# A change to a kernel

A Trainium2 kernel in raw Bass. Each change is traced through the code before it is run; then its result is given, and at the end why.

## The inputs

From the reference program:

~~~python
kernel_name = 'mk_decoder_preln_d2_seqx_r2_93de48'
~~~

The reference program's inputs, by name, type and shape:

~~~text
x: float32 [2, 2048, 512]
ctx_1024: float32 [2, 77, 512]
mask_BxSxS2_ff1: float32 [2, 2048, 77]
L0_attn_Wq: float32 [512, 512]
L0_attn_bq: float32 [512]
L0_attn_Wk: float32 [512, 512]
L0_attn_bk: float32 [512]
L0_attn_Wv: float32 [512, 512]
L0_attn_bv: float32 [512]
L0_xattn_Wq: float32 [512, 512]
L0_xattn_bq: float32 [512]
L0_xattn_Wk: float32 [512, 512]
L0_xattn_bk: float32 [512]
L0_xattn_Wv: float32 [512, 512]
L0_xattn_bv: float32 [512]
L0_ffn_qweights: int32 [6, 512, 512]
L0_ffn_scales: float32 [6, 512, 32]
L0_ffn_biases: float32 [6, 512]
L0_ffn_lora_a: float32 [6, 32, 512]
L0_ffn_lora_b: float32 [6, 512, 32]
L0_ffn_ln_gamma: float32 [3, 512]
L0_ffn_ln_beta: float32 [3, 512]
L1_attn_Wq: float32 [512, 512]
L1_attn_bq: float32 [512]
L1_attn_Wk: float32 [512, 512]
L1_attn_bk: float32 [512]
L1_attn_Wv: float32 [512, 512]
L1_attn_bv: float32 [512]
L1_attn_k_kernel: float32 [512, 1024]
L1_attn_k_D: float32 [512]
L1_attn_ssm_kernel: float32 [512, 1024]
L1_attn_D: float32 [512]
L1_attn_Wo: float32 [512, 512]
L1_attn_bo: float32 [512]
L1_xattn_Wq: float32 [512, 512]
L1_xattn_Wk: float32 [512, 512]
L1_xattn_Wv: float32 [512, 512]
L1_xattn_Wo: float32 [512, 512]
L1_ffn_gate_kernel: float32 [512, 64]
L1_ffn_w0: float32 [64, 512, 1024]
L1_ffn_w1: float32 [64, 512, 1024]
L1_ffn_wo: float32 [64, 1024, 512]
~~~

## The kernel

This version passes the check below. Parts that the changes do not touch are left out, as marked.

~~~python
import numpy as np
import concourse.bass as bass
from concourse import mybir
from contextlib import ExitStack
F32 = mybir.dt.float32
I32 = mybir.dt.int32
U32 = mybir.dt.uint32
ALU = mybir.AluOpType
ACT = mybir.ActivationFunctionType
AX = mybir.AxisListType
P = 128
B, S, D = 2, 2048, 512
N = B * S
# ... lines 14 to 23 left out
    def __init__(self, st, name, per, unit=1, lead=1):
        self.sem = st.sem(name)
        self.per, self.unit, self.lead = per, unit, lead
# ... lines 27 to 41 left out
    def sb(self, name, shape, dt=F32):
        return self.ctx.enter_context(self.nc.sbuf_tensor(f"{self.name}_{name}", shape, dt, side=self.side))
# ... lines 44 to 50 left out
    def count(self, name, per, unit=1, lead=1):
# ... lines 52 to 71 left out
def over_whole(eng, n, first, main):
    first()
# ... lines 74 to 83 left out
class Front:
    def __init__(self, st, ps, bank, src, x=None, xn=None, xT=None, norm=True, x_in=None):
        self.st, self.src, self.norm = st, src, norm
# ... lines 87 to 89 left out
        self.bank, self.ps = bank, ps
# ... lines 91 to 147 left out
    def turn(self, pe, c, p, ident, nb=2):
# ... lines 149 to 156 left out
        bank = self.ps[:, self.bank + j % nb, :]
# ... lines 158 to 164 left out
    def keep_tile(self, act, c, p, j, nb=2):
        act.wait_ge(*self.tp_done(c, j + 1))
        act.activation(self.xT[:, p, :, j * P:(j + 1) * P],
                       self.ps[:, self.bank + j % nb, :].rearrange("p (k t) -> p k t", k=KD),
                       ACT.Copy).then_inc(self.xT_done.sem, 1)
def stage_attention(nc, x_in, x_out, ident_d, tri_d, wqT, wkT, wv, bq, bk, bv):
    NJ = S // P
    with Stage(nc, "at") as st:
        ps = st.banks()
# ... lines 174 to 245 left out
        after = lambda b, g, it: b * NW + WIDE.index((g, it)) + 1
        def wide_after(j):
            if j < 4:
                return range(4 * j, 4 * j + 4)
            mine = [n for n, (g, _) in enumerate(WIDE) if g == j // 4 - 1]
# ... lines 251 to 267 left out
        def _(sp):
# ... lines 269 to 285 left out
            sp.dma_start(bqT[:, :], bq.rearrange("(k p) -> p k", p=P), allow_slow_non_contiguous=True).then_inc(consts_in, 16)
# ... lines 287 to 420 left out
        def _(act):
            def keep(c):
                for j in range(TJ):
                    act.wait_ge(x_mm, part(c, j))
                    t = (c % CB) * TJ + j
                    act.activation(xT[:, :, t * P:(t + 1) * P], ps[:, j % 2, :].rearrange("p (k t) -> p k t", k=KD), ACT.Copy).then_inc(xT_done, 1)
# ... lines 427 to 434 left out
            for m in range(KD):
                act.wait_ge(m_mm, m + 1)
                act.activation(m_w[:, m, :], ps[:, 4 + m, :], ACT.Copy).then_inc(m_set, 1)
# ... lines 438 to 459 left out
        def _(pe):
            def turn(c):
# ... lines 462 to 510 left out
            turn(0)
            pe.wait_ge(m_set, KD)
            pe.wait_ge(u_set, 3)
            for b in range(B):
                for ci in range(1, CB):
                    turn(b * CB + ci)
# ... lines 517 to 536 left out
                if b + 1 < B:
                    turn((b + 1) * CB)
                for n in wide_after(NJ):
                    wide(b, n)
def pick(t, b):
# ... lines 542 to 546 left out
    return v.rearrange(f"p o {' '.join(rest)} -> p (o {rest[0]}) {' '.join(rest[1:])}")
# ... lines 548 to 554 left out
def open_cross(nc, tag, side, x_in, ident_d, ctxT_d, wq, wk, wv, bq=None, bk=None, bv=None, edge=False):
    st = Stage(nc, tag, side)
    st.y = st.sb("y", [P, 2, TJ, D]) if edge else None
    st.tail = st.sem("tail")
    st.ident = st.sb("ident", [P, P])
    st.ctxT = st.sb("ctxT", [P, KD, B * SK])
    st.wk = st.sb("wk", [P, KD, D])
    st.wv = st.sb("wv", [P, KD, D])
    st.wq = st.sb("wq", [P, KD, D])
    st.x = st.sb("x", [P, XR, TJ, D])
    st.bias = st.sb("bias", [P, 3, KD])
    st.bvB = st.sb("bvB", [SK, D])
    st.ident_in = st.sem("ident_in")
    st.c_ld = st.sem("c_ld")
    st.k_ld = [st.sem(f"k_ld{k}") for k in range(KD)]
    st.v_ld = st.sem("v_ld")
    st.b_ld = st.sem("b_ld")
    st.q_in = st.sem("q_in")
    st.x_ld = [st.sem(f"x_ld{r}") for r in range(XR)]
    def early(sp):
# ... lines 575 to 580 left out
        if bq is not None:
            sp.dma_start(st.bias[:, 1, :], bk.rearrange("(k p) -> p k", p=P), allow_slow_non_contiguous=True).then_inc(st.b_ld, 16)
            sp.dma_start(st.bvB[:, :], bv.rearrange("(o n) -> o n", o=1).to_broadcast([SK, D])).then_inc(st.b_ld, 16)
            sp.dma_start(st.bias[:, 0, :], bq.rearrange("(k p) -> p k", p=P), allow_slow_non_contiguous=True).then_inc(st.b_ld, 16)
        sp.dma_start(st.wq[:, :, :], weight_view(wq)).then_inc(st.q_in, 16)
    st.early = early
    return st
def stage_cross(nc, st, ahead, nxt, x_in, x_out, mask_d, biased=False, wo=None, xn_out=None):
    HB = H // 2
    U = 2 * TJ
    G = NC * U
# ... lines 592 to 595 left out
    scale = 1.0 / float(np.sqrt(HD))
# ... lines 597 to 599 left out
    with st:
        ps = st.banks()
# ... lines 602 to 641 left out
        v_set = st.sem("v_set")
# ... lines 643 to 682 left out
        for g in range(-U, END):
# ... lines 684 to 687 left out
            for c in range(NC):
                for t in range(TJ):
                    if turn_step(c, t) == g:
                        side.append(("turn", c * TJ + t))
# ... lines 692 to 698 left out
        def freed(events, n):
# ... lines 700 to 702 left out
            return {"turn": xT_done, "q": q_done, "out": y_done}[kind], i + 1
        side_at = {e: n for n, e in enumerate(side)}
        wide_at = {e: n for n, e in enumerate(wide)}
# ... lines 706 to 804 left out
        def _(dve):
# ... lines 806 to 892 left out
            for b in range(B):
                dve.wait_ge(kv_mm, KD + b + 1)
                if biased:
                    dve.wait_ge(b_ld, 48)
                    dve.tensor_tensor(v_s[:, b], ps[0:SK, 6 + b, :], bvB[:, :], ALU.add).then_inc(v_set, 1)
                else:
                    dve.tensor_copy(v_s[:, b], ps[0:SK, 6 + b, :]).then_inc(v_set, 1)
# ... lines 900 to 937 left out
        def _(act):
            def keep(c, t):
# ... lines 940 to 942 left out
                act.activation(xT[:, c % 2, :, t * P:(t + 1) * P], ps[:, 5, :].rearrange("p (k t) -> p k t", k=KD), ACT.Copy).then_inc(xT_done, 1)
            def keep_q(c, m):
# ... lines 945 to 950 left out
                else:
                    i = act.activation(qT[:, c % 2, m, :], bank, ACT.Copy, scale=scale)
                i.then_inc(q_done, 1)
            def keep_row(T):
# ... lines 955 to 957 left out
                act.activation(rxT[:, T % 4].rearrange("p k t -> p (k t)"), ps[:, 5, :], ACT.Copy).then_inc(nxt.xT_done, 1)
            def keep_logits(k):
# ... lines 960 to 963 left out
                act.activation(nxt.lg[:, c % 2, t:t + 2, :].rearrange("p t e -> p (t e)"), ps[:, 5, 0:2 * NE], ACT.Copy).then_inc(nxt.lg_done, 1)
            def keep_ranks(c):
# ... lines 966 to 968 left out
                act.activation(rk[:, :], ps[:, 5, 0:(TJ + 1) * NE], ACT.Copy).then_inc(rank_kept, 1)
# ... lines 970 to 972 left out
            for m in range(KD):
                act.wait_ge(kv_mm, m + 1)
                for h in range(4):
                    q = slice(h * HD, (h + 1) * HD)
# ... lines 977 to 980 left out
                    else:
                        i = act.activation(dst, src, ACT.Copy)
                i.then_inc(k_set, 1)
            if biased:
                act.activation(bias[:, 2, :], bias[:, 0, :], ACT.Copy, scale=scale).then_inc(bias_set, 1)
# ... lines 986 to 990 left out
            for g in range(END if onward else G + LV):
                v = g - LV
                if 0 <= v < G:
# ... lines 994 to 997 left out
                    act.activation(oT[:, T % 2, 2 * half:2 * half + 2, :].rearrange("p k t -> p (k t)"), ps[:, 4, 0:2 * P], ACT.Copy).then_inc(o_done, 1)
                v = g - LT
                if 0 <= v < G:
# ... lines 1001 to 1003 left out
                    act.activation(pT[:, v % 2].rearrange("s (b h) t -> s b h t", b=2),
                                   ps[0:SK, 2:4, :].rearrange("s b (h t) -> s b h t", h=4), ACT.Copy).then_inc(pT_done, 1)
# ... lines 1006 to 1026 left out
        def _(pe):
            def turn(c, t):
                n = side_at["turn", c * TJ + t]
# ... lines 1030 to 1044 left out
            def score(g):
# ... lines 1046 to 1053 left out
                for mm in range(2):
                    m = 2 * half + mm
                    for o in range(2):
                        rows = slice(o * P // 2, (o + 1) * P // 2)
                        i = pe.matmul(ps[:, o, mm * 2 * SK:(mm + 1) * 2 * SK], qT[rows, c % 2, m, j * P:(j + 1) * P], kblk[rows, c // CB, m, :],
# ... lines 1059 to 1125 left out
            for t in range(TJ):
                turn(0, t)
            pe.wait_ge(q_in, 16)
            pe.wait_ge(v_set, B)
# ... lines 1130 to 1135 left out
            for g in range(END if onward else G + LO + 1):
# ... lines 1137 to 1146 left out
                for c in range(1, NC):
                    for t in range(TJ):
                        if turn_step(c, t) == g:
                            turn(c, t)
# ... lines 1151 to 1160 left out
def open_ffn(nc, side, x_in, ident_d, qw, scT, la, lbT):
    R = la.shape[1]
    st = Stage(nc, "ff", side)
    st.R = R
    st.ident = st.sb("ident", [P, P])
    st.tail = st.sem("tail")
    st.x = st.sb("x", [P, 2, TJ, D])
    st.qi = st.sb("qi", [P, KD, D], I32)
    st.sc = st.sb("sc", [P, KD, D])
    st.la = st.sb("la", [KD * R, 2, P])
    st.lb = st.sb("lb", [KD * R, 2, D])
    st.ident_in = st.sem("ident_in")
    st.x_in = [st.sem("x_in0"), st.sem("x_in1")]
    st.q_in = st.sem("q_in")
    st.lora_in = st.sem("lora_in")
    def load_w(sp, b, i):
# ... lines 1177 to 1180 left out
        if i == 0:
            for k in range(KD):
                rows = slice(k * R, (k + 1) * R)
                sp.dma_start(st.la[rows], la[2 * b:2 * b + 2, :, k * P:(k + 1) * P].rearrange("i r d -> r i d")).then_inc(st.lora_in, 16)
                sp.dma_start(st.lb[rows], lbT[2 * b:2 * b + 2].rearrange("i r d -> r i d")).then_inc(st.lora_in, 16)
# ... lines 1186 to 1189 left out
    st.load_w, st.early = load_w, early
    return st
def stage_ffn(nc, st, nxt, x_in, x_out, bias, gamma, beta):
# ... lines 1193 to 1198 left out
    with st:
        ps = st.banks()
# ... lines 1201 to 1264 left out
        unit_at = {u: g for g, u in enumerate(units)}
# ... lines 1266 to 1272 left out
        for n, (b, i, k) in enumerate(QUARTERS):
# ... lines 1274 to 1296 left out
        def rows(s, u=None):
            c = s % NC
            return slice(c * CH, (c + 1) * CH) if u is None else slice(c * CH + u * P, c * CH + (u + 1) * P)
        lora_bank = lambda n: n if n < KD else side_bank(("l", n))
        lo, hi = slice(0, HW), slice(HW, D)
# ... lines 1302 to 1366 left out
        def _(pool):
# ... lines 1368 to 1391 left out
            def mix_rows(s, tb):
# ... lines 1393 to 1400 left out
                a11, a12 = hT[:, 0:HK, rows(s, tb)], hT[:, HK:KD, rows(s, tb)]
                a21, a22 = hT[:, 0:HK, rows(s, tb + 2)], hT[:, HK:KD, rows(s, tb + 2)]
# ... lines 1403 to 1454 left out
        def _(dve):
# ... lines 1456 to 1564 left out
            def places(g):
# ... lines 1566 to 1568 left out
                first = rows(s).start
                return [hT[:, tb + 2 * r, first + h * HW:first + (h + 1) * HW] for r in range(2) for h in range(2)]
# ... lines 1571 to 1638 left out
        def _(act):
# ... lines 1640 to 1653 left out
            def keep(c, j):
                act.wait_ge(x_mm, part(c, j))
                act.activation(hT[:, :, rows(c, j)], ps[:, side_bank(("x", c, j)), :].rearrange("p (k t) -> p k t", k=KD), ACT.Copy).then_inc(hT_set, 1)
# ... lines 1657 to 1689 left out
        def _(pe):
# ... lines 1691 to 1694 left out
            def turn(c, j):
# ... lines 1696 to 1706 left out
            def lora(n):
                b, i, k = QUARTERS[n]
                span = slice(k * st.R, (k + 1) * st.R)
# ... lines 1710 to 1713 left out
            def product(bank, lhs, rhs, first):
                for k in range(HK):
                    i = pe.matmul(bank[:, 0:HW], lhs[:, k], rhs[:, k], start=first and k == 0, stop=k == HK - 1, skip_group_check=not first)
                return i
            def operands(g):
                kind, s, tb = units[g]
                v = w[:, s // NC % 2, kind]
                mine, next_ = slice(tb * P, (tb + 1) * P), slice(HW + tb * P, HW + (tb + 1) * P)
                if kind == FIRST:
                    h = lambda k, u: hT[:, k:k + HK, rows(s, u)]
# ... lines 1724 to 1755 left out
            def side_work(g, slot):
                kind, s, tb = units[g]
                if kind == FIRST:
# ... lines 1759 to 1764 left out
                    if slot == 2 - tb and s == 0:
                        for j in (2 * tb, 2 * tb + 1):
                            turn(1, j)
# ... lines 1768 to 1770 left out
                else:
                    if slot == 1 - tb and s + 2 < NC:
                        for j in (2 * tb, 2 * tb + 1):
                            turn(s + 2, j)
# ... lines 1775 to 1829 left out
            def whole(g):
# ... lines 1831 to 1836 left out
                for i in range(2):
# ... lines 1838 to 1842 left out
                    for k in range(KD):
                        o = pe.matmul(bank[:, k * P:(k + 1) * P], hT[:, k, rows(s, u)], ident[:, :], start=False, stop=k == KD - 1)
# ... lines 1845 to 1853 left out
            for j in range(TJ):
                turn(0, j)
# ... lines 1856 to 1864 left out
    st = Stage(nc, tag, side)
    st.tail = st.sem("tail")
    st.ident = st.sb("ident", [P, P])
    st.x0 = st.sb("x0", [P, TJ, D])
    st.ident_in = st.sem("ident_in")
    st.x_in = [st.sem("x_in0"), st.sem("x_in1")]
# ... lines 1871 to 1873 left out
    st.early = early
    return st
def stage_project(nc, st, nxt, x_in, outs, ws, biases):
# ... lines 1877 to 1884 left out
    with st:
        ps = st.banks()
# ... lines 1887 to 1905 left out
        low = lambda n: slice(n * NPC, (n + 1) * NPC)
        high = lambda n: slice(NH + n * NPC, NH + (n + 1) * NPC)
# ... lines 1908 to 2052 left out
        def _(pe):
# ... lines 2054 to 2056 left out
            def product(bank, lhs, rhs, first):
                for k in range(HK):
                    i = pe.matmul(bank[:, 0:NPC], lhs[:, k], rhs[:, k], start=first and k == 0, stop=k == HK - 1, skip_group_check=not first)
                return i
            def rows(c, tb, right, lower):
# ... lines 2062 to 2065 left out
            def p4(g):
# ... lines 2067 to 2070 left out
                product(ps[:, g % 2], rows(c, tb, 1, 1), t_s[:, T4, :, low(n)], False).then_inc(p4_mm, 1)
            f.turn(pe, 0, 0, ident)
            pe.wait_ge(wl_in, 32)
            for g in range(W):
# ... lines 2075 to 2081 left out
                product(a, rows(c, tb, 0, 0), wl[:, 0:HK, low(n)], True).then_inc(p1_mm, 1)
# ... lines 2083 to 2086 left out
                product(b, rows(c, tb, 1, 0), wl[:, HK:, low(n)], True).then_inc(p2_mm, 1)
# ... lines 2088 to 2092 left out
                if g >= 2:
                    pe.wait_ge(c12_done, g - 1)
                pe.wait_ge(s_done, 4 * c + 1)
                product(e, mixed(c, tb, S1), t_s[:, T1, :, low(n)], True).then_inc(p5_mm, 1)
                if u == UC - 1 and c + 1 < NC:
                    f.turn_tile(pe, c + 1, 1 - c % 2, 2, ident)
                if g == 0:
                    pe.wait_ge(t_done, 2)
                pe.wait_ge(c11_set, g + 1)
                pe.wait_ge(s_done, 4 * c + 2)
                product(a, mixed(c, tb, S2), t_s[:, T2, :, low(n)], False).then_inc(p6_mm, 1)
                if u == UC - 1 and c + 1 < NC:
                    f.turn_tile(pe, c + 1, 1 - c % 2, 3, ident)
                pe.wait_ge(c22_set, g + 1)
                pe.wait_ge(s_done, 4 * c + 3)
                product(e, mixed(c, tb, S4), wh[:, HK:, low(n)], False).then_inc(p3_mm, 1)
                if g == 0:
                    pe.wait_ge(t_done, 3)
                pe.wait_ge(c12_set, g + 1)
# ... lines 2112 to 2119 stand in the diff
    t = np.arange(RT)
    lo = P // RES
# ... lines 2122 to 2143 stand in the diff
    return v.rearrange("(p i) (h d) -> p i h d", i=UN, d=CW)[:, :, hh, :]
# ... lines 2145 to 2152 stand in the diff
    st.gain_in = st.sem("gain_in")
    st.tab_in = [st.sem(n) for n in ("split_in", "fwd_in", "inv_in", "join_in")]
    st.x_in = [st.sem("x_in0"), st.sem("x_in1")]
    def early(sp):
        sp.dma_start(st.xin[:, 0], half_rows(kkT, 0)).then_inc(st.x_in[0], 16)
        for i, v in enumerate((kd, dd)):
            sp.dma_start(st.gain[:, :, i, :], v.rearrange("(o h d) -> o h d", o=1, h=D // CW)).then_inc(st.gain_in, 16)
# ... lines 2160 to 2166 stand in the diff
def stage_conv(nc, st, k_in, v_in, kv_d, y_out, kkT, ssT):
    NH = D // CW
    steps = []
    for hh in range(NH):
        for conv in range(2):
            steps.append((hh, conv, None, None))
            steps += [(hh, conv, b, s) for b in range(B) for s in range(2)]
    NST = len(steps)
    is_seg = [b is not None for _, _, b, _ in steps]
    seg_of = [sum(is_seg[:n]) for n in range(NST)]
    hat_of = [n - seg_of[n] for n in range(NST)]
    step_of = [n for n in range(NST) if is_seg[n]]
    split, fwd, inv, join, gain, xin = st.split, st.fwd, st.inv, st.join, st.gain, st.xin
    gain_in, x_in = st.gain_in, st.x_in
    with st:
        ps = st.banks()
# ... lines 2183 to 2189 stand in the diff
        y = st.sb("y", [P, 2, 2, 512])
        v1 = st.sb("v1", [P, 2, 4, CW])
        vt = st.sb("vt", [P, 2, 2, UN, CW])
        v_in_s = [st.sem(f"v_in{p}") for p in range(3)]
        stored = [st.sem(f"stored{p}") for p in range(3)]
        tapped = st.sem("tapped")
        aux_mm = st.sem("aux_mm")
        aux_act = st.sem("aux_act")
        aux_dve = st.sem("aux_dve")
        gt_in = [[st.sem(f"gt_in{p}{q}") for q in range(2)] for p in range(2)]
        z_mm = st.sem("z_mm")
        hat_set = st.sem("hat_set")
        z0_set = st.sem("z0_set")
        zp_done = st.sem("zp_done")
        m_done = st.sem("m_done")
        y_done = st.sem("y_done")
        v_mm = st.sem("v_mm")
        v_set = st.sem("v_set")
        vt_in = [[st.sem(f"vt_in{p}{q}") for q in range(4)] for p in range(2)]
        block = st.ctx.enter_context(nc.Block())
        units = [("split", 0, u) for u in range(8)]
        slot_units = {}
        for n in range(NST + 1):
            for q in range(4):
                mine = []
                if q < 2 and n + 1 < NST:
                    mine = [("split", n + 1, 4 * q + u) for u in range(4)]
                if q >= 2 and n and is_seg[n - 1]:
                    mine = [("join", n - 1, 2 * (q - 2) + u) for u in range(2)]
                slot_units[n, q] = range(len(units), len(units) + len(mine))
                units += mine
        unit_at = {u: a for a, u in enumerate(units)}
        by_dve = [kind == "join" and steps[n][1] == 0 for kind, n, _ in units]
        def taken(a):
            sem = aux_dve if by_dve[a] else aux_act
            return sem, sum(1 for e in by_dve[:a + 1] if e == by_dve[a])
        def group(n, q):
            return 4 * n + q + 1
        def seg_group(n, q):
            return 4 * seg_of[n] + q + 1
        def hat_group(n, q):
            return 4 * hat_of[n] + q + 1
        def zero_group(n, q):
            return 4 * sum(1 for i in range(n) if steps[i][3] == 0) + q + 1
        def one_group(n, q):
            return 4 * sum(1 for i in range(n) if steps[i][3] == 1) + q + 1
        def z_free(n, q):
            if not is_seg[n]:
                return [(hat_set, 2 * hat_group(n, q))]
# ... lines 2239 to 2245 stand in the diff
        def seg_rows(t, n):
            hh, _, b, s = steps[n]
            first = b * S + s * (S // 2)
            return half_rows(t[first:first + S // 2, :], hh)
        @block.sync
        def _(sp):
            def load_x(n):
                hh, conv, b, s = steps[n]
                if n >= 2:
                    sp.wait_ge(aux_mm, unit_at["split", n - 2, 7] + 1)
                    st.plain(sp)
                if b is None:
                    src = half_rows((kkT, ssT)[conv], hh)
                elif conv == 0:
                    src = seg_rows(k_in, n)
                else:
                    e = seg_of[n] - 4
                    sp.wait_ge(stored[e % 3], 16 * (e // 3 + 1))
                    st.plain(sp)
                    src = seg_rows(kv_d, n)
                sp.dma_start(xin[:, n % 2], src).then_inc(x_in[n % 2], 16)
            def load_v(n):
                e = seg_of[n]
                if e >= 3:
                    sp.wait_ge(stored[e % 3], 16 * (e // 3))
                    st.plain(sp)
                sp.dma_start(vb[:, e % 3], seg_rows(v_in, n)).then_inc(v_in_s[e % 3], 16)
            def spread(n, q):
                if n >= 2:
                    sp.wait_ge(z_mm, group(n - 2, 2 * q + 1))
                    st.plain(sp)
                sp.wait_ge(*taken(unit_at["split", n, 4 * q + 3]))
                st.plain(sp)
                for r in range(8):
                    sp.dma_start(gt[:, n % 2, 8 * q + r, :], g1[16 * r:16 * r + 16, q]).then_inc(gt_in[n % 2][q], 16)
            def gather(n, q):
                e = seg_of[n]
# ... lines 2283 to 2289 stand in the diff
                    sp.dma_start(vt[16 * r:16 * r + 16, e % 2, q // 2], v1[:, q % 2, a, :]).then_inc(vt_in[e % 2][q], 16)
            def store(n):
                e = seg_of[n]
                sp.wait_ge(*taken(unit_at["join", n, 3]))
                st.plain(sp)
                dst = kv_d if steps[n][1] == 0 else y_out
                sp.dma_start(seg_rows(dst, n), vb[:, e % 3]).then_inc(stored[e % 3], 16)
            spread(0, 0)
            spread(0, 1)
            for n in range(NST + 1):
                for q in range(4):
                    if slot_back(n, q):
                        gather(*slot_back(n, q))
                    if q == 0 and n < NST and is_seg[n] and steps[n][1] == 0:
                        load_v(n)
                    if q == 0 and n + 2 < NST and n == 0:
                        load_x(2)
                    if q == 2 and n + 3 < NST:
# ... lines 2308 to 2316 left out
        def _(act):
            def take(a):
# ... lines 2319 to 2323 left out
                if kind == "split":
                    if n and u % 4 == 0:
                        prior = n - 1
                        act.wait_ge(gt_in[prior % 2][u // 4], 128 * (prior // 2 + 1))
                    act.activation(g1[:, u // 4, 2 * (u % 4):2 * (u % 4) + 2, :].rearrange("p i d -> p (i d)"), bank, ACT.Copy).then_inc(aux_act, 1)
                else:
                    e = seg_of[n]
                    if e >= 3 and u == 0:
                        act.wait_ge(stored[e % 3], 16 * (e // 3))
                    act.activation(vb[:, e % 3, 2 * u:2 * u + 2, :].rearrange("p i d -> p (i d)"), bank, ACT.Copy).then_inc(aux_act, 1)
            for a in range(8):
                take(a)
            for n in range(NST + 1):
                for q in range(4):
                    if n < NST:
                        hh, conv, b, s = steps[n]
                        if not is_seg[n]:
                            act.wait_ge(z_mm, group(n, q))
# ... lines 2342 to 2355 stand in the diff
                        act.wait_ge(v_mm, h + 1)
# ... lines 2357 to 2364 stand in the diff
        def _(dve):
            def tap(n):
                hh, conv, _, _ = steps[n]
                dve.wait_ge(x_in[n % 2], 16 * (n // 2 + 1))
                dve.tensor_tensor(xin[0:1, n % 2, 0, :], xin[0:1, n % 2, 0, :], gain[0:1, hh, conv, :], ALU.add).then_inc(tapped, 1)
            def point(n, q):
# ... lines 2371 to 2378 stand in the diff
                else:
                    dve.wait_ge(z_mm, group(n, q))
                    dve.wait_ge(m_done, 4 * (g - 1))
                    dve.wait_ge(z0_set, 2 * zero_group(n - 1, q))
                    a, b = (ALU.add, ALU.subtract) if sign > 0 else (ALU.subtract, ALU.add)
                    dve.tensor_tensor(zp[:, 0, :], zr, z0[:, q, 1, :], a).then_inc(zp_done, 1)
                    dve.tensor_tensor(zp[:, 1, :], zi, z0[:, q, 0, :], b).then_inc(zp_done, 1)
                    zr, zi = zp[:, 0, :], zp[:, 1, :]
                    dve.wait_ge(zp_done, 2 * one_group(n, q))
                dve.wait_ge(hat_set, 2 * (4 * hat_of[n] - 4 + q + 1))
                if g > 1:
                    dve.wait_ge(y_done, 2 * (g - 1))
                for i, (z, h) in enumerate(((zr, 0), (zi, 1), (zr, 1), (zi, 0))):
                    dve.tensor_tensor(m[:, i, :], z, hat[:, q, h, :], ALU.mult).then_inc(m_done, 1)
                if g > 2:
                    dve.wait_ge(v_mm, g - 2)
                dve.wait_ge(m_done, 4 * (g - 1) + 2)
                dve.tensor_tensor(y[:, g % 2, 0, :], m[:, 0, :], m[:, 1, :], ALU.subtract).then_inc(y_done, 1)
                dve.wait_ge(m_done, 4 * g)
                dve.tensor_tensor(y[:, g % 2, 1, :], m[:, 2, :], m[:, 3, :], ALU.add).then_inc(y_done, 1)
            def take(a):
                if not by_dve[a]:
                    return
                _, n, u = units[a]
                e = seg_of[n]
                dve.wait_ge(aux_mm, a + 1)
                if u == 0:
                    dve.wait_ge(v_in_s[e % 3], 16 * sum(1 for i in range(e % 3, e + 1, 3) if steps[step_of[i]][1] == 0))
# ... lines 2407 to 2410 left out
            for n in range(NST + 1):
                for q in range(4):
# ... lines 2413 to 2416 left out
                    for a in slot_units[n, q]:
                        take(a)
        @block.tensor
        def _(pe):
            def aux(a):
                kind, n, u = units[a]
                if a >= 2:
                    pe.wait_ge(*taken(a - 2))
                bank = ps[:, a % 2, :]
                if kind == "split":
                    if u == 0:
                        if is_seg[n]:
                            pe.wait_ge(x_in[n % 2], 16 * (n // 2 + 1))
                        else:
                            pe.wait_ge(tapped, hat_of[n] + 1)
                    rows = xin[:, n % 2, 2 * (u % 4):2 * (u % 4) + 2, :].rearrange("p i d -> p (i d)")
                    i = pe.matmul(bank, split[:, u // 4, :], rows, start=True, stop=True)
                else:
                    e = seg_of[n]
                    if u == 0:
                        for q in range(4):
                            pe.wait_ge(vt_in[e % 2][q], 64 * (e // 2 + 1))
                    for q in range(2):
                        rows = vt[:, e % 2, q, 2 * u:2 * u + 2, :].rearrange("p i d -> p (i d)")
                        i = pe.matmul(bank, join[:, q, :], rows, start=q == 0, stop=q == 1)
                i.then_inc(aux_mm, 1)
# ... lines 2443 to 2469 stand in the diff
                aux(a)
            for i in range(1, 4):
                pe.wait_ge(st.tab_in[i], 16)
            spectrum(0, 0)
            for n in range(NST + 1):
# ... lines 2475 to 2485 stand in the diff
        out = st.sb("out", [P, 2, TJ, D])
        ident = st.sb("ident", [P, P])
        w = st.sb("w", [P, KD, D])
        bias = st.sb("bias", [P, D])
        qb = st.sb("q", [P, 2, TJ, D])
        xr = st.sb("xr", [P, 2, TJ, D])
        xb = st.sb("xb", [P, 2, TJ, D])
        f = Front(st, ps, 6, y_in)
        ident_in = st.sem("ident_in")
        w_in = st.sem("w_in")
        bias_in = st.sem("bias_in")
        first_in = [st.sem(f"first_in{j}") for j in range(TJ)]
        q_ld = [st.sem("q_ld0"), st.sem("q_ld1")]
        x_ld = [st.sem("x_ld0"), st.sem("x_ld1")]
        xb_done = st.count("xb_done", 1)
        o_mm = st.count("o_mm", TJ)
        o_done = st.count("o_done", TJ)
        stored = [st.sem("stored0"), st.sem("stored1")]
# ... lines 2504 to 2507 left out
        def _(sp):
            sp.dma_start(ident[:, :], ident_d).then_inc(ident_in, 16)
            def ahead(c, p):
                f.load(sp, c, p)
                sp.dma_start(qb[:, p], chunk_rows(q_in, c)).then_inc(q_ld[p], 16)
                rows(c, p)
            def rows(c, p):
# ... lines 2515 to 2517 left out
            def first():
# ... lines 2519 to 2523 left out
                rows(0, 0)
# ... lines 2525 to 2542 left out
            over_whole(sp, NC, first, main)
# ... lines 2544 to 2555 left out
        def _(dve):
# ... lines 2557 to 2567 left out
            def first():
# ... lines 2569 to 2579 left out
            over_whole(dve, NC, first, main)
# ... lines 2581 to 2591 left out
        def _(pe):
# ... lines 2593 to 2604 left out
            def first():
                turn_idle(pe, ps[:, 0], ident, 24)
                f.turn(pe, 0, 0, ident)
                pe.wait_ge(w_in, 16)
            over_whole(pe, NC, first, main)
NE, FF = 64, 1024
NTL = N // P
G = 64
# ... lines 2613 to 2622 left out
SPAN = DUMP + P
NBUF = 2
RND = float(2 ** 23)
def open_route(nc, tag, side, table, ident_d, gate, consts):
# ... lines 2627 to 2629 left out
    st = Stage(nc, tag, side)
    st.tail = st.sem("tail")
    st.ident = st.sb("ident", [P, P])
    st.gate = st.sb("gate", [P, KD, NE])
    st.before = st.sb("before", [P, P])
    st.iota = st.sb("iota", [P, NE])
    st.region = st.sb("region", [P, NE])
    st.step_buf = st.sb("step_buf", [P, NE])
    st.ranks = st.sb("ranks", [P, NE])
    st.places = st.sb("places", [P, NE])
    st.tiles = st.sb("tiles", [HALF, NG])
    st.token = st.sb("token", [P, NTL])
    st.ones = st.sb("ones", [P, P])
    st.lg = st.sb("lg", [P, 2, TJ, NE])
    st.work = st.sb("work", E3)
    st.at = st.sb("at", [P, NE])
    st.tw = st.sb("tw", [P, 2, NTL, 2])
    st.slot = st.sb("slot", [P, 2, NTL], U32)
    oh = st.sb("oh", [P, 2, 2] + E3[1:])
    both = st.sb("both", [P, 2, TJ + 1, NE])
# ... lines 2650 to 2656 left out
    st.consts_in = st.sem("consts_in")
    st.table_clear = st.sem("table_clear")
    st.one_set = st.sem("one_set")
    st.t_mm = st.sem("t_mm")
    st.xT_done = st.sem("xT_done")
    st.l_mm = st.sem("l_mm")
    st.lg_done = st.sem("lg_done")
    st.picked = st.sem("picked")
    st.both_done = st.sem("both_done")
    st.rank_mm = st.sem("rank_mm")
    st.rank_read = st.sem("rank_read")
    st.scattered = [st.sem("scattered0"), st.sem("scattered1")]
# ... lines 2669 to 2671 left out
    st.ready = 16 * (9 + KD)
# ... lines 2673 to 2675 left out
    iota, lg, work, at, tw, slot = st.iota, st.lg, st.work, st.at, st.tw, st.slot
# ... lines 2677 to 2724 left out
    def count_up(dve, c, bank):
        p = c % 2
        mine = slice(c * TJ, c * TJ + TJ)
# ... lines 2728 to 2734 left out
    def place(dve, c, i):
        p = c % 2
        mine = slice(c * TJ, c * TJ + TJ)
# ... lines 2738 to 2759 left out
    st.early, st.preset, st.step, st.begin, st.choose_first, st.choose_second, st.pair = early, preset, step, begin, choose_first, choose_second, pair
    st.weigh, st.count_up, st.place, st.scatter, st.rank_rows, st.count = weigh, count_up, place, scatter, rank_rows, count
    return st
def stage_route(nc, st, nxt, xn_d, table, own_d, out_d):
    ident, iota, region, step_buf, tiles, token, ones, work, at = st.ident, st.iota, st.region, st.step_buf, st.tiles, st.token, st.ones, st.work, st.at
# ... lines 2765 to 2767 left out
        ps = st.banks()
# ... lines 2769 to 2897 left out
    st = Stage(nc, tag, side)
    st.ident = st.sb("ident", [P, P])
    st.part = st.sb("part", [P, 2])
    st.own = st.sb("own", [1, 3 * NSLOT + 1 + 2 * NE], I32)
    st.own_in = st.sem("own_in")
    st.raw = st.sb("raw", [P, 4, 2])
    st.raw_x = st.sb("raw_x", [P, 4, G // LANES, 2])
    st.raw_in = [st.sem(f"raw_in{p}") for p in range(4)]
    st.raw_x_in = [st.sem(f"raw_x_in{p}") for p in range(4)]
    st.shelf = [st.sb(f"shelf{n}", [P, NBUF, KD * FF]) for n in range(3)]
    st.consts_in = st.sem("consts_in")
    st.w_in = [st.sem(f"w{n}_in") for n in range(3)]
# ... lines 2910 to 2917 left out
    def entry(eng, at, top, low=0):
# ... lines 2919 to 2926 left out
    st.shelve, st.early, st.entry, st.fetch = shelve, early, entry, fetch
    return st
def stage_experts(nc, st, xn_d, table, out_d):
# ... lines 2930 to 2935 left out
    with st:
        ps = st.banks()
# ... lines 2938 to 2963 left out
        def rounds(eng, first, main):
            n = eng.value_load(own[0:1, 3 * NS:3 * NS + 1], min_val=2 * N // G // 4 - 1, max_val=NS // 4 - 1)
            first()
# ... lines 2967 to 2997 left out
        def _(pool):
# ... lines 2999 to 3008 left out
            def first():
# ... lines 3010 to 3023 left out
            n = rounds(pool, first, main)
# ... lines 3025 to 3028 left out
        def _(dve):
# ... lines 3030 to 3063 left out
            def first():
# ... lines 3065 to 3090 left out
            rounds(dve, first, main)
        @block.scalar
        def _(act):
# ... lines 3094 to 3097 left out
            def place(c):
# ... lines 3099 to 3102 left out
                act.activation(w_s[2][:, :], pick(shelf[2], buf), ACT.Copy).then_inc(w_set[2].sem, 1)
# ... lines 3104 to 3107 left out
            def first():
# ... lines 3109 to 3122 left out
            rounds(act, first, main)
        @block.tensor
        def _(pe):
# ... lines 3126 to 3151 left out
            def first():
# ... lines 3153 to 3159 left out
            rounds(pe, first, main)
def expert_places():
    rank = np.arange(NE)
    fold = np.minimum(2 * rank, 2 * NE - 1 - 2 * rank)
    pair, mate = fold // 2, fold % 2
    half = NE // 4
    return 2 * np.where(pair < half, 2 * pair, 2 * (pair - half) + 1) + mate
def shape_constants():
    f = np.float32
    j = np.arange(P)
    e = np.arange(NE)
    causal = np.where(np.arange(SK)[None] <= np.arange(S)[:, None], 0.0, NEG).astype(f)
    cv = transform_tables()
    return {
        "ident": np.eye(P, dtype=f),
        "tri": np.where(j[None] < j[:, None], NEG, 0.0).astype(f),
        "causal": np.concatenate([causal] * B),
        "t_split": cv[0], "t_fwd": cv[1], "t_inv": cv[2], "t_join": cv[3],
        "before": (j[:, None] < j[None]).astype(f),
        "iota": (e - NE).astype(f)[None],
        "region": (e * N).astype(f)[None],
        "ranks": e.astype(f)[None],
        "places": expert_places().astype(f)[None],
        "step_buf": ((e + 1) % NBUF - e % NBUF).astype(f)[None],
        "tiles": np.arange(NSLOT).reshape(HALF, NG).astype(f),
        "token": (j[:, None] + P * np.arange(NTL)[None]).astype(f),
        "pad": np.tile(np.stack([N + np.arange(G), np.zeros(G)], 1).astype(f), (SPAN // P, 1)).reshape(1, -1),
        "queue": np.stack([j // G, j // LANES], 1).astype(f),
    }
def build_decoder(nc, t, out):
    def rows(name, n=N, w=D, dt=F32):
        return nc.dram_tensor(name, (n, w), dt).ap()
    x1, x2, x3, x4 = (rows(n) for n in ("x1", "x2", "x3", "x4"))
    x5 = out[0:N, :]
    k, v, q, kv, y = (rows(n) for n in ("conv_k", "conv_v", "conv_q", "conv_kv", "conv_y"))
    ident = t["ident"]
    a = lambda n: t["L0_attn_" + n]
    stage_attention(nc, t["x"], x1, ident, t["tri"], a("Wq"), a("Wk"), a("Wv"), a("bq"), a("bk"), a("bv"))
    xn = rows("moe_xn", N + G)
    table = rows("slot_token", SPAN * G, 2)
    own = rows("tile_expert", 1, 3 * NSLOT + 1 + 2 * NE, I32)
    a = lambda n: t["L0_xattn_" + n]
    xa = open_cross(nc, "xa", "left", x1, ident, t["ctxT"], a("Wq"), a("Wk"), a("Wv"), a("bq"), a("bk"), a("bv"), edge=True)
# ... lines 3203 to 3209 left out
    stage_project(nc, pr, cv, x3, [k, v, q], [b("Wk"), b("Wv"), b("Wq")], [b("bk"), b("bv"), b("bq")])
# ... lines 3211 to 3220 left out
def laid_out(inputs):
    t = {n: np.asarray(v) for n, v in inputs.items()}
    t["x"] = t["x"].reshape(N, D)
    t["mask"] = t.pop("mask_BxSxS2_ff1").reshape(N, SK)
    t["ctxT"] = t.pop("ctx_1024").reshape(B * SK, D).T
# ... lines 3226 to 3230 left out
    for n in ("L1_ffn_w0", "L1_ffn_w1"):
        t[n] = t[n].reshape(NE, D, FF // P, QUADS, LANES).transpose(0, 1, 3, 2, 4).reshape(NE, D, FF)
    t.update(shape_constants())
    return {n: np.ascontiguousarray(v) for n, v in t.items()}
def kernel(**inputs):
# ... lines 3236 to 3243 left out
    return r.results[0]["out"][:N].reshape(B, S, D)
~~~

## The check

Each version is built for the chip and then run in the instruction-level simulator with its race detector on. The run must end, and the outputs must be finite and agree with the reference within bounds. A version can fail by a data race, a semaphore race, a deadlock, NaN or inf, wrong values, a read of memory that it has not written, or a refusal by the build. The simulator fills memory that was never written with NaN and refuses most reads of bytes that still belong to an earlier tile.

## Change 1, to the kernel above

~~~diff
--- before.py
+++ after.py
@@ -2112,8 +2112,8 @@
                 pe.wait_ge(s_done, 4 * c + 4)
                 product(a, mixed(c, tb, S3), t_s[:, T3, :, low(n)], False).then_inc(p7_mm, 1)
             p4(W - 1)
-RES = 16
-RT = 64
+RES = 32
+RT = 32
 RORDER = list(range(0, RES, 2)) + list(range(1, RES, 2))
 def transform_tables():
     j = np.arange(RES)
@@ -2122,22 +2122,23 @@
     one = np.eye(lo)
     split = np.zeros((RES, lo, RES, 2, lo))
     join = np.zeros((RES, 2, lo, RES, lo))
-    fwd = np.zeros((2, RT, RES, 2, RT))
-    inv = np.zeros((2, RT, RES // 2, 2, 2, RT))
-    for r, g in enumerate(RORDER):
-        turn = np.pi * (2 * g + 1) * j / 32
+    fwd = np.zeros((2, 2, RT, RES // 2, 2, RT))
+    inv = np.zeros((4, RT, RES // 8, 2, 2, 2, RT))
+    for n, g in enumerate(RORDER):
+        r, o = n // 2, n % 2
+        turn = np.pi * (2 * g + 1) * j / (2 * RES)
         for ri, w in enumerate((np.cos(turn), np.sin(turn))):
-            split[:, :, r, ri, :] = w[:, None, None] * one
-            join[r, ri] = (one[:, None, :] * w[None, :, None]) / 1024
+            split[:, :, n, ri, :] = w[:, None, None] * one
+            join[n, ri] = (one[:, None, :] * w[None, :, None]) / 1024
         phi = t[:, None] * (np.pi * (2 * g + 1) / 2048 + 2 * np.pi * t[None] / RT)
         c, d = np.cos(phi), np.sin(phi)
-        fwd[0, :, r, 0], fwd[1, :, r, 0] = c, -d
-        fwd[0, :, r, 1], fwd[1, :, r, 1] = d, c
-        inv[r % 2, :, r // 2, 0, 0], inv[r % 2, :, r // 2, 1, 0] = c.T, d.T
-        inv[r % 2, :, r // 2, 0, 1], inv[r % 2, :, r // 2, 1, 1] = -d.T, c.T
+        fwd[o, 0, :, r, 0], fwd[o, 1, :, r, 0] = c, -d
+        fwd[o, 0, :, r, 1], fwd[o, 1, :, r, 1] = d, c
+        inv[r % 4, :, r // 4, o, 0, 0], inv[r % 4, :, r // 4, o, 1, 0] = c.T, d.T
+        inv[r % 4, :, r // 4, o, 0, 1], inv[r % 4, :, r // 4, o, 1, 1] = -d.T, c.T
     f = np.float32
-    return (split.reshape(P, 2 * P).astype(f), fwd.reshape(P, RES * P).astype(f),
-            inv.reshape(P, RES * P).astype(f), join.reshape(2, P, P).transpose(1, 0, 2).reshape(P, 2 * P).astype(f))
+    return (split.reshape(P, 2 * P).astype(f), fwd.reshape(P, RES * RT).astype(f),
+            inv.reshape(P, RES * RT).astype(f), join.reshape(2, P, P).transpose(1, 0, 2).reshape(P, 2 * P).astype(f))
 CW = 256
 UN = 8
 def half_rows(v, hh):
@@ -2145,8 +2146,8 @@
 def open_conv(nc, side, k_in, kkT, kd, dd, tables_d):
     st = Stage(nc, "cv", side)
     st.split = st.sb("split", [P, 2, P])
-    st.fwd = st.sb("fwd", [P, RES, 2, RT])
-    st.inv = st.sb("inv", [P, RES // 2, 2, P])
+    st.fwd = st.sb("fwd", [P, RES // 2, 2, RT])
+    st.inv = st.sb("inv", [P, RES // 8, 2, 2, 2 * RT])
     st.join = st.sb("join", [P, 2, P])
     st.gain = st.sb("gain", [1, D // CW, 2, CW])
     st.xin = st.sb("xin", [P, 2, UN, CW])
@@ -2160,7 +2161,7 @@
         sp.dma_start(st.split.rearrange("p a b -> p (a b)"), tables_d[0]).then_inc(st.tab_in[0], 16)
         sp.dma_start(st.fwd.rearrange("p a b c -> p (a b c)"), tables_d[1]).then_inc(st.tab_in[1], 16)
         sp.dma_start(st.xin[:, 1], half_rows(k_in[0:S // 2, :], 0)).then_inc(st.x_in[1], 16)
-        sp.dma_start(st.inv.rearrange("p a b c -> p (a b c)"), tables_d[2]).then_inc(st.tab_in[2], 16)
+        sp.dma_start(st.inv.rearrange("p a b c d -> p (a b c d)"), tables_d[2]).then_inc(st.tab_in[2], 16)
         sp.dma_start(st.join.rearrange("p a b -> p (a b)"), tables_d[3]).then_inc(st.tab_in[3], 16)
     st.early = early
     return st
@@ -2183,7 +2184,7 @@
         hat = st.sb("hat", [P, 4, 2, 512])
         vb = st.sb("vb", [P, 3, UN, CW])
         g1 = st.sb("g1", [P, 2, UN, CW])
-        gt = st.sb("gt", [P, 2, RES, CW])
+        gt = st.sb("gt", [P, 2, RES // 2, CW])
         z0 = st.sb("z0", [P, 4, 2, 512])
         zp = st.sb("zp", [P, 2, 512])
         m = st.sb("m", [P, 4, 512])
@@ -2239,7 +2240,7 @@
             if steps[n][3] == 0:
                 return [(z0_set, 2 * zero_group(n, q))]
             return [(zp_done, 2 * one_group(n, q))]
-        z_bank = lambda n, q: 2 + 2 * (q % 2)
+        ZB, VB = 2, 4
         def slot_back(n, q):
             pn, pq = (n, q - 1) if q else (n - 1, 3)
             return (pn, pq) if 0 <= pn < NST and is_seg[pn] else None
@@ -2283,7 +2284,7 @@
                 if e >= 2:
                     sp.wait_ge(aux_mm, unit_at["join", step_of[e - 2], 3] + 1)
                     st.plain(sp)
-                sp.wait_ge(v_set, 2 * seg_group(n, q))
+                sp.wait_ge(v_set, seg_group(n, q))
                 st.plain(sp)
                 for a in range(4):
                     r = 4 * (q % 2) + a
@@ -2342,14 +2343,14 @@
                             if n:
                                 act.wait_ge(m_done, 4 * seg_group(n - 1, q))
                             for ri in range(2):
-                                act.activation(hat[:, q, ri, :], ps[:, z_bank(n, q) + ri, :], ACT.Copy).then_inc(hat_set, 1)
+                                act.activation(hat[:, q, ri, :], ps[:, ZB + ri, :], ACT.Copy).then_inc(hat_set, 1)
                         elif s == 0:
                             act.wait_ge(z_mm, group(n, q))
                             ones = sum(1 for i in range(n) if steps[i][3] == 1)
                             if ones:
                                 act.wait_ge(zp_done, 2 * (4 * (ones - 1) + q + 1))
                             for ri in range(2):
-                                act.activation(z0[:, q, ri, :], ps[:, z_bank(n, q) + ri, :], ACT.Copy).then_inc(z0_set, 1)
+                                act.activation(z0[:, q, ri, :], ps[:, ZB + ri, :], ACT.Copy).then_inc(z0_set, 1)
                     if slot_back(n, q):
                         bn, bq = slot_back(n, q)
                         h = seg_group(bn, bq) - 1
@@ -2357,8 +2358,7 @@
                         if h >= 2:
                             pe_, pq = (h - 2) // 4, (h - 2) % 4
                             act.wait_ge(vt_in[pe_ % 2][pq], 64 * (pe_ // 2 + 1))
-                        for o in range(2):
-                            act.activation(v1[:, bq % 2, o::2, :], ps[:, 6 + o, :].rearrange("p (a d) -> p a d", a=2), ACT.Copy).then_inc(v_set, 1)
+                        act.activation(v1[:, bq % 2], ps[:, VB:VB + 4, 0:CW], ACT.Copy).then_inc(v_set, 1)
                     for a in slot_units[n, q]:
                         take(a)
         @block.vector
@@ -2371,8 +2371,7 @@
                 s = steps[n][3]
                 sign = 1 if q < 2 else -1
                 g = seg_group(n, q)
-                bank = z_bank(n, q)
-                zr, zi = ps[:, bank, :], ps[:, bank + 1, :]
+                zr, zi = ps[:, ZB, :], ps[:, ZB + 1, :]
                 if s == 0:
                     dve.wait_ge(z0_set, 2 * zero_group(n, q))
                     zr, zi = z0[:, q, 0, :], z0[:, q, 1, :]
@@ -2443,27 +2442,28 @@
             def spectrum(n, q):
                 if q % 2 == 0:
                     pe.wait_ge(gt_in[n % 2][q // 2], 128 * (n // 2 + 1))
-                if group(n, q) > 2:
-                    for w in z_free(*((n, q - 2) if q >= 2 else (n - 1, q + 2))):
+                if group(n, q) > 1:
+                    for w in z_free(*((n, q - 1) if q else (n - 1, 3))):
                         pe.wait_ge(*w)
-                for u in range(2):
-                    for ri in range(2):
+                for first in range(2):
+                    for c in range(4):
                         for o in range(2):
-                            r = 4 * q + 2 * u + o
-                            i = pe.matmul(ps[o * RT:(o + 1) * RT, z_bank(n, q) + ri, u * CW:(u + 1) * CW], fwd[:, r, ri, :],
-                                          gt[:, n % 2, r, :], start=True, stop=True)
+                            ri, r = (first + o) % 2, 4 * q + c
+                            rows = slice(2 * o * RT, 2 * (o + 1) * RT)
+                            i = pe.matmul(ps[c * RT:(c + 1) * RT, ZB + ri, o * CW:(o + 1) * CW], fwd[rows, r, ri, :],
+                                          gt[rows, n % 2, r, :], start=True, stop=True)
                 i.then_inc(z_mm, 1)
             def back(n, q):
                 g = seg_group(n, q)
                 pe.wait_ge(y_done, 2 * g)
                 if g > 1:
-                    pe.wait_ge(v_set, 2 * (g - 1))
-                for u in range(2):
-                    for ri in range(2):
+                    pe.wait_ge(v_set, g - 1)
+                for ri in range(2):
+                    for c in range(4):
                         for o in range(2):
-                            rows = slice(o * RT, (o + 1) * RT)
-                            i = pe.matmul(ps[:, 6 + o, u * CW:(u + 1) * CW], inv[rows, 2 * q + u, ri, :],
-                                          y[rows, g % 2, ri, u * CW:(u + 1) * CW], start=ri == 0, stop=ri == 1)
+                            rows = slice(c * RT, (c + 1) * RT)
+                            i = pe.matmul(ps[2 * o * RT:2 * (o + 1) * RT, VB + c, 0:CW], inv[rows, q, o, ri, :],
+                                          y[rows, g % 2, ri, o * CW:(o + 1) * CW], start=ri == 0, stop=ri == 1)
                 i.then_inc(v_mm, 1)
             pe.wait_ge(st.tab_in[0], 16)
             for a in range(8):
@@ -2475,11 +2475,11 @@
                 for q in range(4):
                     if slot_back(n, q):
                         back(*slot_back(n, q))
+                    for a in slot_units[n, q]:
+                        aux(a)
                     nxt = (n, q + 1) if q < 3 else (n + 1, 0)
                     if nxt[0] < NST:
                         spectrum(*nxt)
-                    for a in slot_units[n, q]:
-                        aux(a)
 def stage_gated_out(nc, tag, nxt, x_in, y_in, q_in, x_out, ident_d, wo, bo):
     with Stage(nc, tag) as st:
         ps = st.banks()
~~~

### Trace

1. The hunks in order.
 - Constants: RES 16→32, RT 64→32.
 - `transform_tables`: fwd, inv, split and join are re-indexed; the flat widths of fwd and inv become RES*RT = 1024.
 - `open_conv`: `st.fwd` [P,16,2,32], `st.inv` [P,4,2,2,64], and a five-name rearrange on the inv load.
 - `gt`: RES // 2 = 16 slots, as many as before.
 - `z_bank` is dropped. `ZB, VB = 2, 4`, so z has banks 2 and 3 only, single buffered, and v has banks 4 to 7.
 - `gather` waits `v_set` at `seg_group`, no longer doubled.
 - ACT: hat and z0 copies read ZB; one copy of `ps[:, VB:VB + 4, 0:CW]` replaces two.
 - DVE: `point` reads ZB.
 - PE: `spectrum` uses K=64, M=32; `back` uses K=32, M=64; aux units move ahead of the next spectrum.

2. Does the split still feed the right rows? `half_rows` puts time row p*8+i on partition p. With lo = 128/32 = 4, p = j*4+l, so time = 32j + 8l + i = 32j + t, with t = 8l+i below RT = 32. The split has 32*2*4 = 256 output columns, two halves of 128 holding 16 values of n, eight partitions each (ri, l). `spread` sends `g1[16r:16r+16, q]` to `gt[:, n%2, 8*q+r]`. Sixteen partitions hold n = 2(8q+r) and the one after it. The gt partition is o*64 + ri*32 + t. `fwd[o, ri, t, r, ...]` flattens to just that order, with r = n//2. It fits.

3. Are the angles right? Frequency f, sample m: phase π(2f+1)m/2048, with m = 32j+t. The j part is π(2g+1)j/64, and `2 * RES` is 64. With f = g+64k the k part is 2πkt/32, and RT is 32. The residues are g = 0..31, half of 64, as 16 of 32 were before; g pairs with 63-g by conjugation. The half-segment factor depends on the parity of f, hence of g: q 0 and 1 cover n = 0..15, which `RORDER` makes even, so `sign = 1 if q < 2 else -1` stays right. The scale 1/1024 still counts 1024 frequencies.

4. `spectrum`, q=1: r = 4..7, c = 0..3. Output is at partitions 32c, columns o*256, bank 2+ri. `lhsT` is `fwd[rows, r, ri, :]` [64,32], and rhs `gt[rows, n % 2, r, :]` [64,256]. Over first = 0,1 each o covers both ri, so all 4*2*2 = 16 blocks are written. hat, z0, zp, m and y share the layout (c,k) by (o,d), so pointwise products match. Every matmul is a complete group with start and stop, so clearing the other columns' bits changes no data.

5. `back`, q=1, c=2, o=1: rows 64..95, `inv[rows, 1, 1, ri, :]` is [32,64], rhs `y[rows, g%2, ri, 256:512]`, output partitions 64..127 of bank 6, columns 0:256. `inv[r % 4, :, r // 4, o, ri, ...]` with r = 4q+c agrees. The two out blocks keep the earlier formulas (c.T and d.T, then -d.T and c.T). Output rows are o*64 + reim*32 + t.

6. Does a start in `back` wipe an open sum? For ri=0 all eight groups start. In bank 4+c, o=0 owns quadrants 0 and 1, o=1 owns 2 and 3. The Trainium skill's PSUM page limits the clear to the bank times the quadrants written, and calls groups in different quadrants independent. The ri=1 pass therefore accumulates properly. Whether the group check is equally fine-grained is not shown; the skill does not say.

7. After `back`: ACT copies [128,4,256] into `v1[:, bq % 2]`, of the same shape. A copy over two banks, `ps[0:SK, 2:4, :]`, exists in this kernel, and 1024 elements are below the 4K PSUM limit. Only columns 0:256, which were written, are read. `gather` sends slot a to `vt[16*r:...]` with r = 4(q%2)+a. Partition = 16r + o*8 + reim*4 + l, with n%16 = 2r+o: join's row order. Correct.

8. Semaphores. `v_set` now rises by 1 per group; both waiters were changed (`seg_group(n, q)` and `g - 1`). For g=1 there is no wait; for g=2 `back` waits 1, the copy of group 1. The y reuse wait `v_mm >= g-2` is untouched.

9. Single z buffer. `spectrum(0,1)` has group 2 > 1 and waits `z_free(0,0)`: hat_set 2, both copies. `spectrum(1,0)` waits `z_free(0,3)`: hat_set 8. For s=0 it waits z0_set at 2*zero_group, ACT being the only PSUM reader, since DVE takes z0. For s=1 it waits zp_done at 2*one_group, after both DVE reads; later products use zp. No read is left uncovered.

10. Is there a cycle? Take PE slot (n,q): `back` of the previous group, aux, spectrum of the next. aux waits `taken(a-2)`. ACT in that slot first copies z(n,q), whose z_mm came in PE's earlier slot, then v, whose `back` PE has already issued, then takes units. The next spectrum waits the reader of (n,q): ACT's copy, or zp in `point(n,q)`. That point needs m_done of g-1, z0_set and its z_mm, all from earlier slots; its y part needs v_mm g-2, from the previous slot. DVE's loop lines placing `point` are left out; a join slot has only two units, so aux never waits on a DVE take of its own slot. No cycle shows.

11. Row tiles sharing a bank. The TensorE rule wants different row tiles kept off one bank at a time; the measured collision is bank × quadrant. In `spectrum`, o=0 writes bank 2 while o=1 writes bank 3; then they swap. Matmul 8 (o=1, bank 3, quadrant 3) is followed by 9 (o=0, bank 3, quadrant 0): one bank, different quadrants. The same bank and quadrant from the other row tile comes seven later (number 2, then 9), and 9 reuses the array tile of number 1, which started just before 2. Starts and ends are in program order, so an overlap is unlikely, though AWS's per-bank wording is stricter. In `back`, row tile c owns bank 4+c alone.

12. Legality. Start partitions are 0/32/64/96 for rows and columns, which the Trainium skill allows; each output is 1 KiB inside one bank. Tables shrink and gt is unchanged, so space falls.

13. Weighing up: indices, angles, counts and waits all close. The riskiest new access is the second half of `spectrum`, swapping banks between row tiles; `ri, r = (first + o) % 2, 4 * q + c` keeps neighbours apart and meetings in different quadrants. A bank conflict there is the main residual doubt, with a group check behind it. The forecast is a pass.

Verdict before the run: it passes the check (chance of passing: 78 in 100).

### Result

The version failed with a data race.

~~~text
PsumBankConflict: PSUM bank conflict (core 0): PE WRITE(cv_ps) and the earlier PE WRITE(cv_ps) both use PSUM bank 3, partitions 0-31, and nothing orders them: the earlier instruction is PE instruction #5238 and engine PE is only synchronized with PE instructions through #5234. PSUM collision: two Tensor Engine matmuls from different row tiles (stationary operands at SBUF partitions 64 and 0, tiling mode 64x32) write the same PSUM bank quadrant (partitions 0-31 and 0-31) without ordering. The PE array runs different row tiles of one tiling mode concurrently; on trn2 this is NRT error 1004 (PSUM_COLLISION) at 4 or more fp32 columns per matmul and silently wrong sums at 1-2 columns.
Prior Instruction I-20051 :  PE Matmult out=[dt.float32@cv_ps_set+1792:[[4096, 32], [1, 256]]] in=[dt.float32@cv_gt_set+524288:[[8192, 64], [1, 256]], dt.float32@cv_fwd_set+65568:[[1024, 64], [1, 32]]] start_tensor_calc=True stop_tensor_calc=True tile_size=(64, 32) tile_position=(64, 0) 
Current Instruction I-20058 :  PE Matmult out=[dt.float32@cv_ps_set+1536:[[4096, 32], [1, 256]]] in=[dt.float32@cv_gt_set:[[8192, 64], [1, 256]], dt.float32@cv_fwd_set+32:[[1024, 64], [1, 32]]] start_tensor_calc=True stop_tensor_calc=True tile_size=(64, 32) tile_position=(0, 0) 
~~~

## Trying a fix

Step 11 names this pair: instruction #5238 (o=1, stationary at partition 64) is its number 2, the current write at offset 1536 its number 9, both in bank 3, partitions 0-31. Program order is insufficient. Giving each `o` its own bank removes the sharing without another wait.

~~~diff
--- before.py
+++ after.py
@@ -2242,4 +2242,6 @@
             return [(zp_done, 2 * one_group(n, q))]
         ZB, VB = 2, 4
+        z_part = lambda ri: ps[:, ZB:ZB + 2, ri * CW:(ri + 1) * CW]
+        halves = lambda v: v.rearrange("p (o d) -> p o d", o=2)
         def slot_back(n, q):
             pn, pq = (n, q - 1) if q else (n - 1, 3)
@@ -2344,5 +2346,5 @@
                                 act.wait_ge(m_done, 4 * seg_group(n - 1, q))
                             for ri in range(2):
-                                act.activation(hat[:, q, ri, :], ps[:, ZB + ri, :], ACT.Copy).then_inc(hat_set, 1)
+                                act.activation(halves(hat[:, q, ri, :]), z_part(ri), ACT.Copy).then_inc(hat_set, 1)
                         elif s == 0:
                             act.wait_ge(z_mm, group(n, q))
@@ -2351,5 +2353,5 @@
                                 act.wait_ge(zp_done, 2 * (4 * (ones - 1) + q + 1))
                             for ri in range(2):
-                                act.activation(z0[:, q, ri, :], ps[:, ZB + ri, :], ACT.Copy).then_inc(z0_set, 1)
+                                act.activation(halves(z0[:, q, ri, :]), z_part(ri), ACT.Copy).then_inc(z0_set, 1)
                     if slot_back(n, q):
                         bn, bq = slot_back(n, q)
@@ -2372,5 +2374,5 @@
                 sign = 1 if q < 2 else -1
                 g = seg_group(n, q)
-                zr, zi = ps[:, ZB, :], ps[:, ZB + 1, :]
+                zr, zi = z_part(0), z_part(1)
                 if s == 0:
                     dve.wait_ge(z0_set, 2 * zero_group(n, q))
@@ -2381,6 +2383,6 @@
                     dve.wait_ge(z0_set, 2 * zero_group(n - 1, q))
                     a, b = (ALU.add, ALU.subtract) if sign > 0 else (ALU.subtract, ALU.add)
-                    dve.tensor_tensor(zp[:, 0, :], zr, z0[:, q, 1, :], a).then_inc(zp_done, 1)
-                    dve.tensor_tensor(zp[:, 1, :], zi, z0[:, q, 0, :], b).then_inc(zp_done, 1)
+                    dve.tensor_tensor(halves(zp[:, 0, :]), zr, halves(z0[:, q, 1, :]), a).then_inc(zp_done, 1)
+                    dve.tensor_tensor(halves(zp[:, 1, :]), zi, halves(z0[:, q, 0, :]), b).then_inc(zp_done, 1)
                     zr, zi = zp[:, 0, :], zp[:, 1, :]
                     dve.wait_ge(zp_done, 2 * one_group(n, q))
@@ -2446,10 +2448,10 @@
                     for w in z_free(*((n, q - 1) if q else (n - 1, 3))):
                         pe.wait_ge(*w)
-                for first in range(2):
+                for ri in range(2):
                     for c in range(4):
                         for o in range(2):
-                            ri, r = (first + o) % 2, 4 * q + c
+                            r = 4 * q + c
                             rows = slice(2 * o * RT, 2 * (o + 1) * RT)
-                            i = pe.matmul(ps[c * RT:(c + 1) * RT, ZB + ri, o * CW:(o + 1) * CW], fwd[rows, r, ri, :],
+                            i = pe.matmul(ps[c * RT:(c + 1) * RT, ZB + o, ri * CW:(ri + 1) * CW], fwd[rows, r, ri, :],
                                           gt[rows, n % 2, r, :], start=True, stop=True)
                 i.then_inc(z_mm, 1)
~~~

Bank 2 now receives only o=0 and bank 3 only o=1, so no bank quadrant meets two row tiles inside a spectrum, and the reader waits still separate groups. All SBUF layouts and semaphore counts stay. New risks are the two-bank views on ACT and DVE; behind them stand the interleaved sums of `back`, which the failing run had likely not reached. A pass is expected. Chance of passing: 84 in 100.

The patched version passed the check.

The run confirms that `spectrum` no longer conflicts and that the two-bank views and the interleaved sums of `back` pass the check; the patched version was not run on a chip. The patch cures the fault: each bank of z has one row tile, with no wait added. It keeps the 64-row contraction and the alternation of `o`, and gives up the bank swap by `first` and ri-per-bank storage in PSUM. `back` needs no mending.

## Why change 1 failed

The deciding rule stands on the Trainium skill's PSUM page and in the message: different row tiles of one tiling mode must not write one bank quadrant without ordering. The page measured error 1004 at four or more fp32 columns, and these matmuls have 256. A chip is exposed, though whether this spacing collides was not run. Before the change `spectrum` contracted all 128 rows, a single row tile, and `back` gave each `o` its own bank, `6 + o`.

The trace in hindsight. Step 11 found the very pair, "number 2, then 9", and then dismissed it: "Starts and ends are in program order, so an overlap is unlikely". Ordered starts and ends do not keep two matmuls apart. The Trainium skill's TensorE page has different tiles starting about 4 ns apart and running together.

The eight matmuls of the first pass use eight distinct 64x32 array tiles. Number 9 reuses the array tile of number 1, so it follows number 1, while nothing makes it wait for number 2 to finish. As number 1 "started just before 2", number 9 can begin as number 2 is ending, which is no separation. The PSUM page leaves this ordering to software, and the printed loop has no wait between the passes.

Step 13's "meetings in different quadrants" is false: numbers 2 and 9 share quadrant 0 of bank 3. Within one pass the two row tiles keep to different banks, but the swap by `first` sends each into the bank that the other has just written. The clearance of `back` in step 11 stands, since row tile c alone owns bank `VB + c`.

To carry over. When a matmul is split into row tiles, list for each PSUM bank and quadrant every row tile that writes it; two different ones of one tiling mode need a wait or an explicit drain between them, or separate banks or quadrants; separate banks also meet AWS's stricter per-bank wording. Issue distance and in-order completion on TensorE do not replace that wait.
